# Convolution with context, top-2 routed experts, per-sample mixing, quantized linear

A Trainium2 kernel in raw Bass, and a series of changes to it. Each change is traced through the code, then its result is given.

The kernel runs three phases over 32 groups of 128 token rows. `step1` transposes and convolves each group, adds a context row from `ctx_bc`, scores eight experts and ranks the top two; `step2` walks 71 expert blocks, where the tensor engine multiplies, the vector engine adds a row of `be_bc` and the scalar engine applies Relu; `step3` adds the pairs to `x`, mixes channels and applies a linear layer unpacked from 4-bit words. Each engine runs its own instruction stream, and the sync, scalar and gpsimd queues issue the transfers. Many buffers are small rings, and named semaphores order producers and consumers, with 16 per completed transfer and 1 per counted compute instruction.

## The inputs

The reference program's inputs, by name, type and shape:

~~~text
x: float32 [128, 32, 512]
cond_128: float32 [128, 128]
fside_S_0: float32 [32]
L0_cond_weight: float32 [32, 8, 9]
L0_cond_c_weight: float32 [32, 128]
L0_ffn_W_gate: float32 [512, 8]
L0_ffn_b_gate: float32 [8]
L0_ffn_W_e: float32 [8, 512, 512]
L0_ffn_b_e: float32 [8, 512]
L1_cond_W0: float32 [128, 128]
L1_cond_b0: float32 [128]
L1_cond_W1: float32 [128, 128]
L1_cond_b1: float32 [128]
L1_cond_W2: float32 [128, 8]
L1_cond_b2: float32 [8]
L1_cond_weight: float32 [8, 32, 32, 1]
L1_cond_bias_k: float32 [8, 32]
L1_ffn_qweight: int32 [64, 512]
L1_ffn_scales: float32 [512, 1]
L1_ffn_zeros: float32 [512, 1]
L1_ffn_bias: float32 [512]
~~~

## The kernel

This version passes the check below. Parts that the changes do not touch are left out, as marked.

~~~python
from contextlib import ExitStack
import numpy as np
import concourse.bass as bass
from concourse import mybir
F32 = mybir.dt.float32
BF16 = mybir.dt.bfloat16
F32R = mybir.dt.float32r
I32 = mybir.dt.int32
U32 = mybir.dt.uint32
ALU = mybir.AluOpType
ACT = mybir.ActivationFunctionType
AX = mybir.AxisListType
P = 128
N, C, L = 128, 32, 512
SUB = P // C
NG = N // SUB
TAPS, PAD, CG = 9, 4, 8
PH = L // P
B = 32
MH = P // B
SHIFTS = 3
KW = TAPS + 2 * (PH - 1)
E = 8
REGION = P + N * C
NT = (2 * N * C - E) // P + E
SURE = 2 * N * C // P
U = 4
XR = 4
FR = 8
DR = 8
LK = L + 2
NO_PAIR = 1 << 20
EARLY = 8
AHEAD = 4
PRIMED = 4
BLOCKS = N * C // P
RS = B + 2
RK = 2 * B + 6
def live(i, n):
    return not isinstance(i, int) or 0 <= i < n
def wait(eng, sem, value):
    if not isinstance(value, int) or value > 0:
        eng.wait_ge(sem, value)
def stepped(eng, step, first, lo, hi, last):
    assert (hi - lo) % U == 0 and lo % U == 0
    for i in range(first, lo):
        step(i, i % U)
    with eng.Fori(0, (hi - lo) // U) as k:
        base = k * U + lo
        for j in range(U):
            step(base + j, j)
    for i in range(hi, last):
        step(i, i % U)
def unrolled(step, first, last):
    for i in range(first, last):
        step(i, i % U)
def ring_count(i, j, ring):
    return (i - j % ring) * (16 // ring) + 16
def build_program(nc, x, cond, fside, conv_w, ctx_w, w_gate, b_gate, w_e, b_e,
                  w0, b0, w1, b1, w2, b2, mix_w, mix_b, qweight, scales, zeros, bias, out):
    ctx = ExitStack()
    with ctx:
        def sb(name, shape, dt=F32):
            return ctx.enter_context(nc.sbuf_tensor(name, shape, dt))
        def sem(name):
            return ctx.enter_context(nc.semaphore(name))
        def dram(name, shape):
            return nc.dram_tensor(name, shape, F32, kind="Internal").ap()
        lists_d = dram("lists_d", (E * REGION, LK))
        pairs_d = dram("pairs_d", (2 * N * C, L))
        ctx_d = dram("ctx_d", (N, C))
        mixb_d = dram("mixb_d", (2, N, C))
        mix_d = dram("mix_d", (N, C, C))
        x_g = x.rearrange("(g s) c l -> g (s c) l", s=SUB)
        out_g = out.rearrange("(g s) c l -> g (s c) l", s=SUB)
        pairs_g = pairs_d.rearrange("(g p k) n -> g p k n", p=P, k=2)
        we = sb("we", [P, E, PH, L])
        be_bc = sb("be_bc", [P, E, L])
        rows_r = sb("rows_r", [P, N * C], F32R)
        ctx_bc = rows_r[:, :].bitcast(F32)
        token_rows = rows_r[0:RK, :]
        mix_bd = sb("mix_bd", [P, NG, P])
        wq = sb("wq", [P, 4, L], F32R)
        scale_bc = sb("scale_bc", [P, L])
        zero_bc = sb("zero_bc", [P, L])
        bias_bc = sb("bias_bc", [P, L])
        xt = sb("xt", [P, XR, L])
        ring_a = sb("ring_a", [P, 2, L])
        phases = sb("phases", [P, 2, SUB, P + 2])
        lT = sb("lT", [P, AHEAD, L])
        hT = lT[:, 2:4, :]
        token_list = sb("token_list", [P, U, LK])
        htok = token_list[:, :, 0:L]
        ring_b = sb("ring_b", [P, U, L])
        orow_list = sb("orow_list", [P, 2, LK])
        orow = orow_list[:, :, 0:L]
        ident = sb("ident", [P, P])
        before = sb("before", [P, P], BF16)
        ones = sb("ones", [P, P], BF16)
        wconv = sb("wconv", [P, SHIFTS, PH, C])
# ... lines 101 to 197 left out
        bank = [ctx.enter_context(nc.psum_tensor(f"bank{i}", [P, 512], F32)) for i in range(4)]
        ps_both = ctx.enter_context(nc.psum_tensor("bank45", [P, 2, 512], F32))
        bank += [ps_both[:, 0, :], ps_both[:, 1, :]]
        bank += [ctx.enter_context(nc.psum_tensor(f"bank{i}", [P, 512], F32)) for i in (6, 7)]
# ... lines 202 to 220 left out
        mlp_in = sem("mlp_in")
        q_in = sem("q_in")
        be_in = sem("be_in")
        we_in = sem("we_in")
        x_in = [sem(f"x_in{i}") for i in range(XR)]
        dve_taps = sem("dve_taps")
        act_taps = sem("act_taps")
        wT_done = sem("wT_done")
        wconv_ready = sem("wconv_ready")
        condT_done = sem("condT_done")
        condT_ready = sem("condT_ready")
        ctx_mm = sem("ctx_mm")
        ctx_ready = sem("ctx_ready")
        ctx_out = sem("ctx_out")
        ctx_in = [sem(f"ctx_in{i}") for i in range(2)]
        deq = sem("deq")
        xT_ready = sem("xT_ready")
        ph_done = sem("ph_done")
        ph_ready = sem("ph_ready")
        conv_done = sem("conv_done")
        hT_ready = sem("hT_ready")
        tok_done = sem("tok_done")
        tok_ready = sem("tok_ready")
        logit_ready = sem("logit_ready")
        top_ready = sem("top_ready")
        topi_ready = sem("topi_ready")
        expert_ready = sem("expert_ready")
# ... lines 248 to 269 left out
        result_ready = sem("result_ready")
        result_out = [sem(f"result_out{i}") for i in range(U)]
        key_ready = sem("key_ready")
        pair_ready = sem("pair_ready")
        scatter2_go = sem("scatter2_go")
        pairs_in = [sem(f"pairs_in{i}") for i in range(FR)]
        first_in = [sem(f"first_in{i}") for i in range(PRIMED)]
        x3_in = [sem(f"x3_in{i}") for i in range(XR)]
        ya_ready = sem("ya_ready")
        y_ready = sem("y_ready")
# ... lines 280 to 285 left out
        lin_done = sem("lin_done")
        biased_done = sem("biased_done")
        colsum_done = sem("colsum_done")
        scaled_ready = sem("scaled_ready")
        out_ready = sem("out_ready")
        out_out = [sem(f"out_out{i}") for i in range(2)]
        N_CONSTS = 16
        WARM_START = 8
        N_RANK = 10
        N_NIBBLES = N_RANK + 3 + 2 + 4 * 2
        N_DEQ = N_NIBBLES + 3 + 3 + 3
        CTX_FIRST = 2 * P
        zeros_t = orow_list[:, 0, :]
        lo1, hi1 = U, NG // 2
        mlp_first = NG - 2 * U
        snap = hi1
        counted = snap - 1
        N_EARLY = 19
        lo2, hi2 = 2 * U, NT // U * U - 2 * U
        block = ctx.enter_context(nc.Block())
        def filled_by(g):
            return EARLY + E * (g + 2)
        def y_of(g):
            return htok[:, g, :] if g < PRIMED else y_t[:, g % U, :]
        def pick_taps(copy, phases_of, taps_ready):
            for t in range(SHIFTS):
                for p in phases_of:
                    k0 = PH * t - p + PH - 1
                    ins = copy(wsel[:, t * PH + p, :, :], wfull[:, :, k0:k0 + PH].rearrange("o i q -> o q i"))
                ins.then_inc(taps_ready, 1)
        @block.sync
        def _(sp):
            sp.dma_start(cond_sb[:, :], cond).then_inc(cond_in, 16)
            sp.dma_start(cw_sb[:, :], ctx_w).then_inc(cond_in, 16)
            sp.wait_ge(wfull_zero, 1)
            for s in range(C // CG):
                rows = slice(s * CG, (s + 1) * CG)
                sp.dma_start(wfull[rows, rows, PH - 1:PH - 1 + TAPS], conv_w[rows]).then_inc(convw_in, 16)
            for g in range(XR):
                sp.dma_start(xt[:, g, :], x_g[g]).then_inc(x_in[g], 16)
            sp.wait_ge(ctx_ready, 1)
            sp.dma_start(ctx_d, ctx_sb[:, :]).then_inc(ctx_out, 16)
            sp.wait_ge(ctx_out, 16)
            ctx_row = ctx_d.rearrange("(a n) c -> a (n c)", a=1)
            for i, cols in enumerate((slice(0, CTX_FIRST), slice(CTX_FIRST, N * C))):
                sp.dma_start(ctx_bc[:, cols], ctx_row[:, cols].to_broadcast((P, cols.stop - cols.start))).then_inc(ctx_in[i], 16)
            def load_we(e):
                return sp.dma_start(we[:, bass.ds(e, 1), :, :].rearrange("m a p n -> m (a p n)"),
                                    w_e[bass.ds(e, 1)].rearrange("a (m p) n -> m (a p n)", p=PH)).then_inc(we_in, 16)
            def zero_head(e):
                return sp.dma_start(lists_d[bass.ds(e * REGION, P), :], zeros_t).then_inc(head_out, 16)
            sp.wait_ge(consts, N_CONSTS)
            load_we(0)
            zero_head(0)
            with sp.Fori(0, NG // XR - 1) as k:
                for j in range(XR):
                    sp.wait_ge(xT_ready, k * XR + j + 1)
                    sp.dma_start(xt[:, j, :], x_g[bass.ds(k * XR + XR + j, 1)].rearrange("a p l -> p (a l)")).then_inc(x_in[j], 16)
                load_we(k + 1)
                zero_head(k + 1)
            sp.wait_ge(early, N_EARLY)
            for j, s in enumerate(scattered):
                sp.wait_ge(s, 32 * len(range(j, counted, U)))
            row_reg = sp.alloc_register("row_reg")
            def list_step(s, j):
                a = s + U
                if live(a, NT):
                    ja = j
                    if isinstance(a, int) and a == EARLY:
                        sp.wait_ge(head_out, 16 * E)
                        for i, scat in enumerate(scattered):
                            sp.wait_ge(scat, 32 * len(range(i, NG, U)))
                        sp.wait_ge(tab_ready, 2)
                    if isinstance(a, int) and a < EARLY:
                        sp.reg_load(row_reg, tab_early[0:1, 0, a:a + 1])
                    else:
                        sp.reg_load(row_reg, tab[0:1, bass.ds(a - EARLY, 1)])
                    row = sp.snap(row_reg, min_val=0, max_val=E * REGION - P)
                    if isinstance(a, int) and a < XR:
                        sp.wait_ge(xT_ready, NG - XR + a + 1)
                    else:
                        wait(sp, lT_ready, a - XR + 1)
                        wait(sp, pair_ready, a - XR + 1)
                    for mh in range(MH):
                        sp.dma_start(xt[mh * B:(mh + 1) * B, ja, :].rearrange("r (h n) -> r h n", h=MH),
                                     lists_d[bass.ds(row, P), mh * P:(mh + 1) * P].rearrange("(h r) n -> r h n", r=B)
                                     ).then_inc(list_in[ja], 16)
                    sp.dma_start(keys[:, ja, :], lists_d[bass.ds(row, P), L:LK]).then_inc(list_in[ja], 16)
            for s in range(-U, lo2):
                list_step(s, s % U)
            for g in range(PRIMED):
                sp.dma_start(htok[:, g, :], x_g[g]).then_inc(x3_in[g % XR], 16)
            stepped(sp, list_step, lo2, lo2, hi2 - U, NT - U)
            def load_x(a):
                sp.dma_start(xt[:, a % XR, :], x_g[a]).then_inc(x3_in[a % XR], 16)
            def load_pairs(a):
                sp.dma_start(found[:, a % FR, :, :], pairs_g[a]).then_inc(pairs_in[a % FR], 16)
            sp.wait_ge(lT_ready, NT)
            for g in range(PRIMED, PRIMED + XR):
                load_x(g)
            sp.wait_ge(exp_done, NT)
            for g in range(PRIMED, PRIMED + FR):
                if filled_by(g - 1) < NT:
                    for i, done in enumerate(result_out):
                        sp.wait_ge(done, 16 * len(range(i, min(filled_by(g), NT), U)))
                load_pairs(g)
            def row_step(g, j):
                sp.wait_ge(out_ready, g + 1)
                sp.dma_start(out_g[g], orow[:, j % 2, :]).then_inc(out_out[j % 2], 16)
                a, b = g + PRIMED + XR, g + PRIMED + FR
                if live(a, NG):
                    sp.wait_ge(ya_ready, a - XR + 1)
                    load_x(a)
                if live(b, NG):
                    sp.wait_ge(y_ready, b - FR + 1)
                    load_pairs(b)
            unrolled(row_step, 0, NG)
            for s in out_out:
                sp.wait_ge(s, 16 * (NG // 2))
        @block.gpsimd
        def _(pool):
# ... lines 407 to 454 left out
            for s in range(NT):
                pool.wait_ge(result_ready, s + 1)
                pool.wait_ge(pair_ready, s + 1)
                if s == EARLY:
                    for i, done in enumerate(result_out):
                        pool.wait_ge(done, 16 * len(range(i, EARLY, U)))
                pool.sem_inc(scatter2_go, 1)
                pool.indirect_dma_start(pairs_d, bass.IndirectOffsetOnAxis(ap=pair_i[:, s % DR:s % DR + 1], axis=0),
                                        ring_b[:, s % U, :], None, bounds_check=2 * N * C - 1,
                                        oob_is_err=False).then_inc(result_out[s % U], 16)
                for g in range(PRIMED):
                    if s == filled_by(g) + 2:
                        pool.wait_ge(deq, N_DEQ)
                        for i, done in enumerate(result_out):
                            pool.wait_ge(done, 16 * len(range(i, filled_by(g), U)))
                        wait(pool, y_ready, g - 1)
                        pool.dma_start(pairs_first[:, g % 2, :, :], pairs_g[g]).then_inc(first_in[g], 16)
        @block.scalar
        def _(act):
            act.dma_start(fs_bc[:, :], fside.rearrange("(a c) -> a c", a=1).to_broadcast((P, C))).then_inc(fs_in, 16)
            act.wait_ge(ident_ready, 2)
            act.copy(g0[:, 0:1], ident[:, 0:1])
            act.wait_ge(convw_in, 16 * (C // CG))
            pick_taps(act.copy, range(PH // 2, PH), act_taps)
            def step1(g, j):
                a = g + 1
                if live(a, NG):
                    wait(act, ph_done, a + 1)
                    wait(act, conv_done, a - 1)
                    act.copy(phases[:, (j + 1) % 2, :, 1:P + 1].rearrange("k s (h l) -> k h s l", h=MH),
                             ps_ph[:, :].rearrange("k (h s l) -> k h s l", h=MH, s=SUB)).then_inc(ph_ready, 1)
                b = g - 2
                if live(b, NG):
                    jb = (j - 2) % U
                    wait(act, expert_ready, b + 1)
                    act.copy(token_list[:, jb, L:LK],
                             expert_of[:, bass.ds(b, 1), 0:2].rearrange("p a k -> p (a k)")).then_inc(key_ready, 1)
                a = g - 1
                if live(a, NG):
                    ja = (j - 1) % U
                    wait(act, partial_ready, a + 1)
                    wait(act, scattered[ja], (a - ja) * (32 // U))
                    rows = htok[:, ja, :].rearrange("t (h b q l) -> t b q h l", h=MH, b=2, q=2)
                    for b in range(2):
                        ins = act.copy(rows[:, b, :, :, :],
                                       ps_both[:, b, 0:2 * (E + P)].rearrange("t (q n) -> t q n", q=2)[:, :, E:].rearrange("t q (h l) -> t q h l", h=MH))
                    ins.then_inc(tok_ready, 1)
                if isinstance(g, int) and g == -1:
                    act.dma_start(bg_bc[:, :], b_gate.rearrange("(a e) -> a e", a=1).to_broadcast((P, E))).then_inc(bg_in, 16)
                    act.dma_start(scale_bc[:, :], scales.rearrange("n a -> a n").to_broadcast((P, L))).then_inc(q_in, 16)
                    act.dma_start(zero_bc[:, :], zeros.rearrange("n a -> a n").to_broadcast((P, L))).then_inc(q_in, 16)
                    act.dma_start(bias_bc[:, :], bias.rearrange("(a n) -> a n", a=1).to_broadcast((P, L))).then_inc(q_in, 16)
                if isinstance(g, int) and g == lo1 - 1:
                    for r in range(8):
                        act.dma_start(words[r:P:8, :, :], qweight.rearrange("(q w) n -> w q n", q=PH)).then_inc(q_in, 16)
                    act.dma_start(be_bc[:, :, :].rearrange("p e n -> p (e n)"),
                                  b_e.rearrange("(a e) n -> a (e n)", a=1).to_broadcast((P, E * L))).then_inc(be_in, 16)
                if isinstance(g, int) and g >= mlp_first:
                    if g == mlp_first:
                        act.wait_ge(mlp_in, 16 * 8)
                        act.wait_ge(mlp_mm, 1)
                        act.activation(g0[:, :], ps_misc[:, 0:N], ACT.Gelu, bias=b0_sb[:, 0:1]).then_inc(mlp_ev, 1)
                    if g == mlp_first + 1:
                        act.wait_ge(mlp_mm, 2)
                        act.activation(g1[:, :], ps_misc[:, 0:N], ACT.Gelu, bias=b1_sb[:, 0:1]).then_inc(mlp_ev, 1)
                    if g == mlp_first + 3:
                        act.wait_ge(mlp_ev, 5)
                        act.activation(att_x[:, :], att[:, :], ACT.Exp, accum_out=att_s[:, 0:1]).then_inc(mlp_ev, 1)
            act.wait_ge(pads_ready, 2)
            stepped(act, step1, -1, lo1, hi1, NG + 2)
            act.wait_ge(mlp_mm, 7)
            def step2(s, j):
                a = s
                if live(a, NT):
                    wait(act, sum_ready, a + 1)
                    wait(act, result_out[j], (a - j) * (16 // U))
                    act.activation(ring_b[:, j, :], ring_a[:, j % 2, :], ACT.Relu, scale=0.5).then_inc(result_ready, 1)
            def store_mix():
                act.wait_ge(mlp_ev, 11)
                act.wait_ge(mixb_split, 3)
                act.dma_start(mixb_d[0], mixb_hi[:, :].bitcast(F32)).then_inc(mix_out, 16)
                act.dma_start(mixb_d[1], mixb_lo[:, :].bitcast(F32)).then_inc(mix_out, 16)
                act.dma_start(mix_d, mix_sb[:, :, :]).then_inc(mix_out, 16)
            def load_mix():
                act.wait_ge(mixbd_zero, 1)
                act.wait_ge(mix_out, 48)
                act.wait_ge(mixb_one, 1)
                for half in range(2):
                    pair = 2 * B + 2 * half
                    act.dma_start(token_rows[pair:pair + 2, :].bitcast(F32),
                                  mixb_d[half:half + 1].rearrange("a n c -> a (n c)").to_broadcast((2, N * C))).then_inc(mix_in, 16)
                for s in range(SUB):
                    rows = slice(s * C, (s + 1) * C)
                    act.dma_start(mix_bd[rows, :, rows],
                                  mix_d.rearrange("(g s) i o -> s i g o", s=SUB)[s]).then_inc(mix_in, 16)
            for s in range(lo2):
                step2(s, s % U)
                if s == 6:
                    store_mix()
            for s in range(lo2, 12):
                step2(s, s % U)
                if s == 8:
                    load_mix()
            def step3(g, j):
                if live(g, NG):
                    wait(act, terms_done, g + 1)
                    act.copy(token_rows[0:RS, g * P:(g + 1) * P], ps_terms[j % 2][0:RS, 0:P]).then_inc(thigh_ready, 1)
                a = g + 1
                if live(a, NG):
                    ja = (j + 1) % 2
                    wait(act, mixed_done, a + 1)
                    wait(act, lin_done, a - 1)
                    act.copy(high[:, ja, :], ps_mix[ja][:, :]).then_inc(high_ready, 1)
            stepped(act, step2, 12, 12, hi2, hi2)
            for s in range(hi2, NT):
                step2(s, s % U)
                if s == 60:
# ... lines 572 to 576 left out
        def _(dve):
            def transpose_x(a, ja):
                wait(dve, x_in[ja], ring_count(a, ja, XR))
                wait(dve, ph_done, a - 1)
                dve.transpose(ring_a[:, ja % 2, :].rearrange("m (h q i) -> m q h i", h=MH, q=PH),
                              xt[:, ja, :].rearrange("c (h l q) -> c q h l", h=MH, q=PH)).then_inc(xT_ready, 1)
            dve.memset(wfull[:, :, :], 0.0).then_inc(wfull_zero, 1)
            dve.wait_ge(condT_done, 2)
# ... lines 585 to 596 left out
            def deq_step(ins):
                deqs[0] += 1
                ins.then_inc(deq, 1)
                dve.wait_ge(deq, deqs[0])
            def odd_even():
                deq_step(dve.tensor_scalar(odd_i[:, :], lane_i[:, :], 1, None, ALU.bitwise_and))
                deq_step(dve.tensor_copy(odd[:, :], odd_i[:, :]))
                deq_step(dve.tensor_scalar(even[:, :], odd[:, :], -1.0, 1.0, ALU.mult, ALU.add))
            def nibble_shifts():
                dve.wait_ge(q_in, 16 * (8 + 3))
                deq_step(dve.tensor_scalar(nib_shift[:, :], lane_i[:, :], 7, None, ALU.bitwise_and))
                deq_step(dve.tensor_scalar(nib_shift[:, :], nib_shift[:, :], 2, None, ALU.logical_shift_left))
            def nibbles(first):
                nibble = orow[:, 1, :].bitcast(I32)
                for q in (first, first + 1):
                    deq_step(dve.tensor_scalar(nibble, words[:, q, :], nib_shift[:, 0:1], 15, ALU.logical_shift_right, ALU.bitwise_and))
                    deq_step(dve.tensor_copy(wq[:, q, :], nibble))
# ... lines 614 to 627 left out
            def rank_sums():
                dve.wait_ge(colsum_done, 1)
                deq_step(dve.tensor_tensor(full, ps_low[0][0:RK, :], scale_bc[0:RK, :], ALU.mult))
                deq_step(dve.scalar_tensor_tensor(full, zero_bc[0:RK, :], float(-L), full, ALU.mult, ALU.add))
                deq_step(dve.tensor_scalar(full, full, term[0:RK, 1:2], None, ALU.mult))
            def rank_rows():
                deq_step(dve.scalar_tensor_tensor(full, zero_bc[0:RK, :], term[0:RK, 0:1], full, ALU.mult, ALU.add))
                deq_step(dve.scalar_tensor_tensor(full, bias_bc[0:RK, :], term[0:RK, 2:3], full, ALU.mult, ALU.add))
                deq_step(dve.tensor_copy(full_high.bitcast(F32R), full))
            def rank_split():
                deq_step(dve.tensor_tensor(full_low, full, full_high, ALU.subtract))
                deq_step(dve.tensor_scalar(full, full_high, even[0:RK, 0:1], None, ALU.mult))
                deq_step(dve.scalar_tensor_tensor(terms_w[:, :], full_low, odd[0:RK, 0:1], full, ALU.mult, ALU.add))
# ... lines 641 to 643 left out
            def mix_softmax(step):
                if step == 3:
                    dve.wait_ge(mlp_mm, 3)
                    dve.tensor_tensor(att_n[:, :], ps_misc[:, 0:E], b2_bc[:, :], ALU.add).then_inc(mlp_ev, 1)
                    dve.wait_ge(mlp_ev, 3)
                    dve.tensor_reduce(att_m[:, :], att_n[:, :], AX.X, ALU.max).then_inc(mlp_ev, 1)
                    dve.wait_ge(mlp_ev, 4)
                    dve.tensor_scalar(att[:, :], att_n[:, :], att_m[:, 0:1], None, ALU.subtract).then_inc(mlp_ev, 1)
                if step == 4:
                    dve.wait_ge(mlp_ev, 6)
                    dve.reciprocal(att_r[:, :], att_s[:, :]).then_inc(mlp_ev, 1)
                    dve.wait_ge(mlp_ev, 7)
                    dve.tensor_scalar(att_n[:, :], att_x[:, :], att_r[:, 0:1], None, ALU.mult).then_inc(mlp_ev, 1)
                if step == 5:
                    dve.wait_ge(mlp_mm, 4)
                    dve.tensor_copy(attT[:, :], ps_misc[0:E, 0:N]).then_inc(mlp_ev, 1)
            def step1(g, j):
                a, b = g - 1, g - 2
                ja, jb = (j - 1) % U, (j - 2) % U
                if isinstance(g, int) and g in (0, 2):
                    dve.wait_ge(ctx_in[g // 2], 16)
                if isinstance(g, int) and g >= mlp_first:
                    mix_softmax(g - mlp_first)
                if live(g, NG):
                    wait(dve, conv_done, g + 1)
                    wait(dve, tok_done, g - 1)
                    dve.tensor_tensor(hT[:, j % 2, :].rearrange("m (p s o) -> m s p o", p=PH, s=SUB),
                                      ps_conv[j % 2][:, :].rearrange("m (s p o) -> m s p o", s=SUB, p=PH),
                                      ctx_bc[:, bass.ds(g * P, P)].rearrange("m (s a o) -> m s a o", s=SUB, a=1).to_broadcast((P, SUB, PH, C)),
                                      ALU.add).then_inc(hT_ready, 1)
                if live(g + 2, NG):
                    transpose_x(g + 2, (j + 2) % U)
                if live(a, NG):
                    wait(dve, tok_done, a + 1)
                    dve.tensor_reduce(partial[:, :], ps_both[:, :, 0:2 * (E + P)].rearrange("t b (q n) -> t b q n", q=2)[:, :, :, 0:E].rearrange("t b q e -> t e b q"),
                                      AX.XY, ALU.add).then_inc(partial_ready, 1)
                if live(b, NG):
                    wait(dve, rank_done, b + 1)
                    wait(dve, base_ready, b)
                    dve.tensor_tensor(rank[:, :], ps_rank[:, 0:E], base[:, :], ALU.add).then_inc(rank_ready, 1)
                if live(a, NG):
                    wait(dve, partial_ready, a + 1)
                    dve.tensor_tensor(logit[:, :], partial[:, :], bg_bc[:, :], ALU.add).then_inc(logit_ready, 1)
                if live(a, NG):
                    wait(dve, logit_ready, a + 1)
                if live(b, NG):
                    wait(dve, rank_ready, b + 1)
                    dve.tensor_tensor(base[:, :], base[:, :], ps_rank[:, E:2 * E], ALU.add).then_inc(base_ready, 1)
                if live(a, NG):
                    dve.max(top[:, :], logit[:, :]).then_inc(top_ready, 1)
                    wait(dve, top_ready, a + 1)
                if live(b, NG):
                    for k in range(2):
                        dve.scalar_tensor_tensor(picked[:, k, :], iota_e[:, :], expert_of[:, bass.ds(b, 1), 1 + k:2 + k].rearrange("p a k -> p (a k)"),
                                                 rank[:, :], ALU.is_equal, ALU.mult,
                                                 accum_out=row_of[:, bass.ds(b, 1), k:k + 1].rearrange("p a k -> p (a k)")).then_inc(row_ready, 1)
                if live(a, NG):
                    dve.max_index(topi[:, :], top[:, :], logit[:, :]).then_inc(topi_ready, 1)
                if live(b, NG):
                    wait(dve, row_ready, 2 * b + 2)
                    wait(dve, scattered[jb], (b - jb) * (32 // U))
                    dve.tensor_scalar(row_i[:, jb, :], row_of[:, bass.ds(b, 1), :].rearrange("p a k -> p (a k)"), 0.0, None, ALU.add).then_inc(rowi_ready, 1)
                if live(a, NG):
                    wait(dve, topi_ready, a + 1)
                    dve.tensor_scalar(expert_of[:, bass.ds(a, 1), 1:3].rearrange("p a k -> p (a k)"), topi[:, 0:2], 0.0, None, ALU.add).then_inc(expert_ready, 1)
                    wait(dve, expert_ready, a + 1)
                    e1, e2 = (expert_of[:, bass.ds(a, 1), 1 + k:2 + k].rearrange("p a k -> p (a k)") for k in range(2))
                    dve.tensor_scalar(chosen1[:, :], iota_e[:, :], e1, None, ALU.is_equal).then_inc(chosen1_ready, 1)
                    wait(dve, chosen1_ready, a + 1)
                    wait(dve, rank_done, a - 3)
                    dve.scalar_tensor_tensor(chosen[:, ja, :], iota_e[:, :], e2, chosen1[:, :], ALU.is_equal, ALU.add).then_inc(chosen_ready, 1)
            n_early = [0]
            def early_op(*stage):
                for ins in stage:
                    ins.then_inc(early, 1)
                n_early[0] += len(stage)
            def early_wait():
                dve.wait_ge(early, n_early[0])
# ... lines 722 to 763 left out
            def step1_late(g, j):
                step1(g, j)
                if snap <= g <= snap + 10:
                    early_table(g - snap)
            def transpose_list(a, ja):
                wait(dve, list_in[ja], (a - ja) * (80 // XR) + 80)
                wait(dve, exp_done, a - AHEAD + 1)
                dve.transpose(lT[:, ja, :].rearrange("m (p h r) -> m h p r", p=PH, h=MH),
                              xt[:, ja, :].rearrange("r (h p l) -> r h p l", h=MH, p=PH)).then_inc(lT_ready, 1)
                wait(dve, result_out[ja], 16 * ((a - DR - ja) // U + 1))
                dve.scalar_tensor_tensor(pair_i[:, a % DR:a % DR + 1], keys[:, ja, 1:2], slot_expert[:, a:a + 1],
                                         keys[:, ja, 0:1], ALU.not_equal, ALU.add).then_inc(pair_ready, 1)
            def add_bias(s, j):
                if isinstance(s, int) and s < EARLY:
                    expert = dve.value_load(tab_early[0:1, 1, s:s + 1], min_val=0, max_val=E - 1)
                else:
                    expert = dve.value_load(tab[1:2, bass.ds(s - EARLY, 1)], min_val=0, max_val=E - 1)
                wait(dve, exp_done, s + 1)
                wait(dve, result_ready, s - 1)
                dve.tensor_tensor(ring_a[:, j % 2, :], ps_exp[j % 2][:, :],
                                  be_bc[:, bass.ds(expert, 1), :].rearrange("p a n -> p (a n)"), ALU.add).then_inc(sum_ready, 1)
            stepped(dve, step1, 0, lo1, hi1, hi1)
            for g in range(hi1, NG - 2):
                step1_late(g, g % U)
            assert n_early[0] == N_EARLY
            early_wait()
            transpose_list(0, 0)
            step1(NG - 2, (NG - 2) % U)
            transpose_list(1, 1)
            step1(NG - 1, (NG - 1) % U)
            dve.wait_ge(tok_done, NG - 1)
            transpose_list(2, 2)
            step1(NG, NG % U)
            dve.wait_ge(tok_done, NG)
            transpose_list(3, 3)
            dve.wait_ge(be_in, 16)
            add_bias(0, 0)
            step1(NG + 1, (NG + 1) % U)
            add_bias(1, 1)
            n = [0]
            def then(*stage):
                for ins in stage:
                    ins.then_inc(table, 1)
                n[0] += len(stage)
                dve.wait_ge(table, n[0])
            dve.wait_ge(base_ready, NG)
            then(dve.scalar_tensor_tensor(tint[:, :], base[:, :], float(P - 1), region[:, :], ALU.add, ALU.subtract))
            then(dve.tensor_scalar(tshift[:, :], tint[:, :], 7, None, ALU.logical_shift_right))
            then(dve.tensor_tensor(late_n[:, :], tshift[:, :], early_taken[:, :], ALU.subtract))
            then(dve.tensor_tensor(least_n, late_n[:, :].rearrange("p (a e) -> p a e", a=1).to_broadcast((P, BLOCKS, E)), block_i, ALU.min),
                 dve.scalar_tensor_tensor(offs[:, :], late_n[:, :], float(-P), base[:, :], ALU.mult, ALU.add))
            then(dve.tensor_reduce(below[:, :], least_n, AX.X, ALU.add))
# ... lines 816 to 819 left out
            then(dve.tensor_scalar(prefix[:, 0, E:], late_n[:, :], block_at[:, 0:1], None, ALU.is_gt),
                 dve.scalar_tensor_tensor(least[:, :], late_n[:, :], block_at[:, 0:1], one_row[:, 0:E], ALU.min, ALU.mult, accum_out=blocks_done[:, :]))
            then(dve.tensor_tensor(prefix[:, 1, E:], prefix[:, 0, E:], prefix[:, 0, E - 1:2 * E - 1], ALU.add),
                 dve.tensor_tensor(turn[:, :], lane[:, :], blocks_done[:, :], ALU.subtract))
# ... lines 824 to 837 left out
            def copy_mix(k):
                dve.wait_ge(mlp_mm, 5 + k)
                src = ps_kernels[k][:, :].rearrange("n (o i) -> n i o", i=C)
                dve.tensor_copy(mix_sb[:, :, k * 16:k * 16 + 16], src).then_inc(mlp_ev, 1)
            def split_mix_bias():
                dve.wait_ge(mlp_mm, 7)
                dve.tensor_copy(mixb_sb[:, :], ps_misc[:, 0:C]).then_inc(mixb_split, 1)
                dve.tensor_copy(mixb_hi[:, :], ps_misc[:, 0:C]).then_inc(mixb_split, 1)
                dve.wait_ge(mixb_split, 2)
                dve.tensor_tensor(mixb_lo[:, :], mixb_sb[:, :], mixb_hi[:, :].bitcast(F32), ALU.subtract).then_inc(mixb_split, 1)
# ... lines 848 to 855 left out
            def step2(s, j):
                if live(s + AHEAD - 2, NT):
                    transpose_list(s + AHEAD - 2, (j + AHEAD - 2) % U)
                if isinstance(s, int) and s in side_work:
                    side_work[s]()
                if live(s, NT):
                    add_bias(s, j)
            def step3(g, j):
# ... lines 864 to 869 left out
                if PRIMED <= a < NG:
                    wait(dve, x3_in[ja], ring_count(a, ja, XR))
                    wait(dve, pairs_in[a % FR], (a - PRIMED) // FR * 16 + 16)
                    wait(dve, out_ready, a - 3)
                    dve.tensor_tensor(y_t[:, ja, :], xt[:, ja, :], found[:, a % FR, 0, :], ALU.add).then_inc(ya_ready, 1)
                if live(c, NG):
                    wait(dve, lin_done, c + 1)
                    scaled = ps_lin[c % U][:, :]
                    dve.tensor_tensor(scaled, scaled, scale_bc[:, :], ALU.mult).then_inc(scaled_ready, 1)
                if PRIMED <= a < NG:
                    wait(dve, ya_ready, a + 1)
                    wait(dve, terms_done, a - FR + 1)
                    dve.scalar_tensor_tensor(y_t[:, ja, :], y_t[:, ja, :], 1.0, found[:, a % FR, 1, :], ALU.mult, ALU.add,
                                             accum_out=ysum[:, a % FR:a % FR + 1]).then_inc(y_ready, 1)
                if live(g, NG):
                    wait(dve, thigh_ready, g + 1)
# ... lines 886 to 891 left out
            def first_y(g):
                def add_pairs():
                    dve.wait_ge(x3_in[g % XR], 16)
                    dve.wait_ge(first_in[g], 16)
                    dve.tensor_tensor(htok[:, g, :], htok[:, g, :], pairs_first[:, g % 2, 0, :], ALU.add).then_inc(ya_ready, 1)
                    dve.wait_ge(ya_ready, g + 1)
                    dve.scalar_tensor_tensor(htok[:, g, :], htok[:, g, :], 1.0, pairs_first[:, g % 2, 1, :], ALU.mult, ALU.add,
                                             accum_out=ysum[:, g:g + 1]).then_inc(y_ready, 1)
                return add_pairs
            def first_low():
                dve.wait_ge(mix_in, 16 * (2 + SUB))
                step3(-1, U - 1)
            side_work = {6: split_mix_bias, 9: rank_masks, 10: odd_even, 11: nibble_shifts, 12: lambda: nibbles(0), 13: lambda: nibbles(2),
# ... lines 905 to 911 left out
        def _(pe):
            def warm_up(times):
                for _ in range(times):
                    pe.transpose(bank[0][:, 0:P], ident[:, :], ident[:, :])
            def transpose_phases(a, ja):
                wait(pe, xT_ready, a + 1)
                wait(pe, ph_ready, a)
                for h in range(MH):
                    mm = pe.transpose(ps_ph[:, h * P:(h + 1) * P], ring_a[:, ja % 2, h * P:(h + 1) * P], ident[:, :])
                mm.then_inc(ph_done, 1)
# ... lines 922 to 955 left out
            def count_ranks(a, ja):
                wait(pe, chosen_ready, a + 1)
                wait(pe, base_ready, a)
                pe.matmul(ps_rank[:, 0:E], before[:, :], chosen[:, ja, :], start=True, stop=True)
                pe.matmul(ps_rank[:, E:2 * E], ones[:, :], chosen[:, ja, :], start=True, stop=True).then_inc(rank_done, 1)
# ... lines 961 to 972 left out
            def step1(g, j):
                if live(g, NG):
                    wait(pe, ph_ready, g + 1)
                    wait(pe, hT_ready, g - 1)
                    if isinstance(g, int) and g == 0:
                        pe.wait_ge(wconv_ready, SHIFTS)
                    for s in range(SUB):
                        for t in range(SHIFTS):
                            mm = pe.matmul(ps_conv[j % 2][:, s * P:(s + 1) * P], phases[:, j % 2, s, t:t + P],
                                           wconv[:, t, :, :].rearrange("k p o -> k (p o)"),
                                           start=(t == 0), stop=(t == SHIFTS - 1))
                    mm.then_inc(conv_done, 1)
                if live(g + 1, NG):
                    transpose_phases(g + 1, j + 1)
                for_rank = (count_ranks, g - 2, (j - 2) % U)
                for_gate = (gate_and_rows, g - 1, (j - 1) % U)
                last = isinstance(g, int) and g == NG
                for part, a, ja in (for_gate, for_rank) if last else (for_rank, for_gate):
                    if live(a, NG):
                        part(a, ja)
                if isinstance(g, int) and g >= mlp_first:
                    mix_layers(g - mlp_first)
# ... lines 995 to 1007 left out
            def step2(s, j):
                if isinstance(s, int) and s >= SURE:
                    in_use = pe.value_load(tab[2:3, s - EARLY:s - EARLY + 1], min_val=0, max_val=1)
                    with pe.If(in_use > 0):
                        product(s, j)
                    with pe.Else():
                        pe.wait_ge(exp_done, s)
                        pe.wait_ge(lT_ready, s + 1)
                        pe.sem_inc(exp_done, 1)
                else:
                    product(s, j)
                if isinstance(s, int) and s == 15:
                    pe.wait_ge(deq, N_NIBBLES)
                    for q in range(PH):
                        mm = pe.matmul(ps_low[0][0:RK, :], ones_r[:, :], wq[:, q, :], start=(q == 0), stop=(q == 3))
                    mm.then_inc(colsum_done, 1)
# ... lines 1024 to 1034 left out
            pe.transpose(ps_misc[0:3, 256:256 + P], tab_f[:, :], ident[:, :]).then_inc(tab_done, 1)
            pe.matmul(ps_misc[:, 256 + P:256 + 2 * P], tab_f[:, 1:2].to_broadcast((P, P)), ident[:, :], start=True, stop=True).then_inc(tab_done, 1)
            for s in range(5, EARLY):
                product(s, s % U)
# ... lines 1039 to 1046 left out
            def sum_terms(a):
                wait(pe, tlow_ready, a - 1)
                pe.matmul(ps_terms[a % 2][0:RS, 0:P], ysum[:, a % FR:a % FR + 1].to_broadcast((P, RS)),
                          mix_bd[:, a, :], start=True, stop=True).then_inc(terms_done, 1)
            def step3(g, j):
# ... lines 1052 to 1054 left out
                if live(g, NG):
                    wait(pe, high_ready, g + 1)
                    wait(pe, out_ready, g - 3)
                    if g == 2:
                        pe.wait_ge(sum_ready, NT)
                    for q in range(PH):
                        pe.matmul(ps_lin[j][:, :], high[:, j % 2, q * P:(q + 1) * P], wq[:, q, :],
# ... lines 1062 to 1076 left out
            for s in range(hi2 - U, NT):
                step2(s, s % U)
                if s == 58:
                    pe.wait_ge(mix_in, 16 * (2 + SUB))
                    pe.wait_ge(deq, N_DEQ)
                    mix_group(0)
# ... lines 1083 to 1087 left out
_INS = ['x', 'cond_128', 'fside_S_0', 'L0_cond_weight', 'L0_cond_c_weight', 'L0_ffn_W_gate', 'L0_ffn_b_gate',
# ... lines 1089 to 1091 left out
def kernel(**inputs):
# ... lines 1093 to 1096 left out
    for name in _INS:
        a = np.ascontiguousarray(inputs[name])
        arrays[f"in_{name}"] = a
        args.append(nc.dram_tensor(f"in_{name}", a.shape, mybir.dt.from_np(a.dtype), kind="ExternalInput").ap())
    result = nc.dram_tensor("out", (N, C, L), F32, kind="ExternalOutput").ap()
# ... lines 1102 to 1105 left out
~~~

## The check

Each version is built for the chip and then run in the instruction-level simulator with its race detector on. The run must end, and the outputs must be finite and agree with the reference within bounds. A version can fail by a data race (a PSUM bank conflict among them), a semaphore race, a deadlock, NaN or inf, wrong values, a read of memory that it has not written, or a refusal by the build. The simulator fills memory that was never written with NaN and refuses most reads of bytes that still belong to an earlier tile.

## Change 1, to the kernel above

~~~diff
--- before.py
+++ after.py
@@ -295,6 +295,7 @@
         N_NIBBLES = N_RANK + 3 + 2 + 4 * 2
         N_DEQ = N_NIBBLES + 3 + 3 + 3
         CTX_FIRST = 2 * P
+        CTX_PIECE = U * P
         zeros_t = orow_list[:, 0, :]
         lo1, hi1 = U, NG // 2
         mlp_first = NG - 2 * U
@@ -327,7 +328,7 @@
             sp.dma_start(ctx_d, ctx_sb[:, :]).then_inc(ctx_out, 16)
             sp.wait_ge(ctx_out, 16)
             ctx_row = ctx_d.rearrange("(a n) c -> a (n c)", a=1)
-            for i, cols in enumerate((slice(0, CTX_FIRST), slice(CTX_FIRST, N * C))):
+            for i, cols in enumerate((slice(0, CTX_FIRST), slice(CTX_FIRST, CTX_PIECE))):
                 sp.dma_start(ctx_bc[:, cols], ctx_row[:, cols].to_broadcast((P, cols.stop - cols.start))).then_inc(ctx_in[i], 16)
             def load_we(e):
                 return sp.dma_start(we[:, bass.ds(e, 1), :, :].rearrange("m a p n -> m (a p n)"),
@@ -338,6 +339,9 @@
             load_we(0)
             zero_head(0)
             with sp.Fori(0, NG // XR - 1) as k:
+                cols = bass.ds(k * CTX_PIECE + CTX_PIECE, CTX_PIECE)
+                sp.wait_ge(xT_ready, k * XR + 1)
+                sp.dma_start(ctx_bc[:, cols], ctx_row[:, cols].to_broadcast((P, CTX_PIECE))).then_inc(ctx_in[1], 16)
                 for j in range(XR):
                     sp.wait_ge(xT_ready, k * XR + j + 1)
                     sp.dma_start(xt[:, j, :], x_g[bass.ds(k * XR + XR + j, 1)].rearrange("a p l -> p (a l)")).then_inc(x_in[j], 16)
@@ -501,14 +505,10 @@
                     ins.then_inc(tok_ready, 1)
                 if isinstance(g, int) and g == -1:
                     act.dma_start(bg_bc[:, :], b_gate.rearrange("(a e) -> a e", a=1).to_broadcast((P, E))).then_inc(bg_in, 16)
-                    act.dma_start(scale_bc[:, :], scales.rearrange("n a -> a n").to_broadcast((P, L))).then_inc(q_in, 16)
-                    act.dma_start(zero_bc[:, :], zeros.rearrange("n a -> a n").to_broadcast((P, L))).then_inc(q_in, 16)
-                    act.dma_start(bias_bc[:, :], bias.rearrange("(a n) -> a n", a=1).to_broadcast((P, L))).then_inc(q_in, 16)
-                if isinstance(g, int) and g == lo1 - 1:
-                    for r in range(8):
-                        act.dma_start(words[r:P:8, :, :], qweight.rearrange("(q w) n -> w q n", q=PH)).then_inc(q_in, 16)
-                    act.dma_start(be_bc[:, :, :].rearrange("p e n -> p (e n)"),
-                                  b_e.rearrange("(a e) n -> a (e n)", a=1).to_broadcast((P, E * L))).then_inc(be_in, 16)
+                if isinstance(g, int) and hi1 + 2 <= g < hi1 + 6:
+                    e = slice((g - hi1 - 2) * 2, (g - hi1 - 2) * 2 + 2)
+                    act.dma_start(be_bc[:, e, :].rearrange("p e n -> p (e n)"),
+                                  b_e[e].rearrange("(a e) n -> a (e n)", a=1).to_broadcast((P, 2 * L))).then_inc(be_in, 16)
                 if isinstance(g, int) and g >= mlp_first:
                     if g == mlp_first:
                         act.wait_ge(mlp_in, 16 * 8)
@@ -549,6 +549,13 @@
                                   mix_d.rearrange("(g s) i o -> s i g o", s=SUB)[s]).then_inc(mix_in, 16)
             for s in range(lo2):
                 step2(s, s % U)
+                act.dma_start(words[s:P:8, :, :], qweight.rearrange("(q w) n -> w q n", q=PH)).then_inc(q_in, 16)
+                if s == 1:
+                    act.dma_start(scale_bc[:, :], scales.rearrange("n a -> a n").to_broadcast((P, L))).then_inc(q_in, 16)
+                if s == 3:
+                    act.dma_start(zero_bc[:, :], zeros.rearrange("n a -> a n").to_broadcast((P, L))).then_inc(q_in, 16)
+                if s == 5:
+                    act.dma_start(bias_bc[:, :], bias.rearrange("(a n) -> a n", a=1).to_broadcast((P, L))).then_inc(q_in, 16)
                 if s == 6:
                     store_mix()
             for s in range(lo2, 12):
@@ -662,6 +669,8 @@
                 ja, jb = (j - 1) % U, (j - 2) % U
                 if isinstance(g, int) and g in (0, 2):
                     dve.wait_ge(ctx_in[g // 2], 16)
+                elif j == 0 and live(g, NG):
+                    wait(dve, ctx_in[1], g * (16 // U) + 16)
                 if isinstance(g, int) and g >= mlp_first:
                     mix_softmax(g - mlp_first)
                 if live(g, NG):
@@ -796,7 +805,7 @@
             step1(NG, NG % U)
             dve.wait_ge(tok_done, NG)
             transpose_list(3, 3)
-            dve.wait_ge(be_in, 16)
+            dve.wait_ge(be_in, 16 * 4)
             add_bias(0, 0)
             step1(NG + 1, (NG + 1) % U)
             add_bias(1, 1)
~~~

The change splits the `ctx_bc` load into pieces issued inside the sync loop, splits the `be_bc` load in four, and moves the `words`, `scale_bc`, `zero_bc` and `bias_bc` loads into the scalar engine's `step2` loop. Two things are to be checked: whether each count awaited on `ctx_in[1]` proves that the piece about to be read has landed, and whether `q_in` covers every load before `nibble_shifts` proceeds.

`ctx_in[1]` now gets 16 from the load of columns 256 to 511 and 16 from each of the seven trips of the sync loop. The vector engine awaits 16 in `step1(2)` and 32 in `step1(4)`. Trip 0 issues its piece after `sp.wait_ge(xT_ready, k * XR + 1)`, a count of 1. `step1(0)` and `step1(1)` each run a `transpose_x`, so that count is reached before `step1(2)`, and the loop does not wait for the earlier load to land.

Both transfers can therefore be in flight on one semaphore. The Trainium skill's page "DMA: Bandwidth & Descriptors" says that each engine adds its own 1 and that such transfers fill each other's count. The 16 awaited in `step1(2)` may be made up in part by piece 0 while some of the data of columns 256 to 511 is still missing.

`q_in` gets eight `words` loads for s = 0 to 7 and one more at s = 1, 3 and 5: 11 × 16 = 176, exactly `16 * (8 + 3)`. That place holds; the wait on `ctx_in[1]` does not identify its transfer.

Verdict: it fails with a semaphore race.

Result: the version failed with a semaphore race.

~~~text
SemaphoreRace: DVE (I-2571) waits for semaphore $132 ctx_in1 >= 16, which can be met by SP (I-67) (incremented it to 16) and also by SP (I-89) (incremented it to 32): on hardware the wait may pass after either.
~~~

## Change 2, to the kernel above

~~~diff
--- before.py
+++ after.py
@@ -27,6 +27,7 @@
 U = 4
 XR = 4
 FR = 8
+DEPTH = 3
 DR = 8
 LK = L + 2
 NO_PAIR = 1 << 20
@@ -232,7 +233,7 @@
         ctx_mm = sem("ctx_mm")
         ctx_ready = sem("ctx_ready")
         ctx_out = sem("ctx_out")
-        ctx_in = [sem(f"ctx_in{i}") for i in range(2)]
+        ctx_in = [sem(f"ctx_in{i}") for i in range(3)]
         deq = sem("deq")
         xT_ready = sem("xT_ready")
         ph_done = sem("ph_done")
@@ -295,6 +296,7 @@
         N_NIBBLES = N_RANK + 3 + 2 + 4 * 2
         N_DEQ = N_NIBBLES + 3 + 3 + 3
         CTX_FIRST = 2 * P
+        CTX_PIECE = U * P
         zeros_t = orow_list[:, 0, :]
         lo1, hi1 = U, NG // 2
         mlp_first = NG - 2 * U
@@ -338,7 +340,11 @@
             load_we(0)
             zero_head(0)
             with sp.Fori(0, NG // XR - 1) as k:
+                cols = bass.ds(k * CTX_PIECE + CTX_PIECE, CTX_PIECE)
                 for j in range(XR):
+                    if j == 2:
+                        sp.wait_ge(xT_ready, k * XR + 3)
+                        sp.dma_start(ctx_bc[:, cols], ctx_row[:, cols].to_broadcast((P, CTX_PIECE))).then_inc(ctx_in[2], 16)
                     sp.wait_ge(xT_ready, k * XR + j + 1)
                     sp.dma_start(xt[:, j, :], x_g[bass.ds(k * XR + XR + j, 1)].rearrange("a p l -> p (a l)")).then_inc(x_in[j], 16)
                 load_we(k + 1)
@@ -371,24 +377,25 @@
                                      lists_d[bass.ds(row, P), mh * P:(mh + 1) * P].rearrange("(h r) n -> r h n", r=B)
                                      ).then_inc(list_in[ja], 16)
                     sp.dma_start(keys[:, ja, :], lists_d[bass.ds(row, P), L:LK]).then_inc(list_in[ja], 16)
-            for s in range(-U, lo2):
+            for s in range(-U, 20):
                 list_step(s, s % U)
-            for g in range(PRIMED):
-                sp.dma_start(htok[:, g, :], x_g[g]).then_inc(x3_in[g % XR], 16)
-            stepped(sp, list_step, lo2, lo2, hi2 - U, NT - U)
+                if s >= 16:
+                    g = s - 16
+                    sp.dma_start(htok[:, g, :], x_g[g]).then_inc(x3_in[g % XR], 16)
+            stepped(sp, list_step, 20, 20, hi2 - U, NT - U)
             def load_x(a):
                 sp.dma_start(xt[:, a % XR, :], x_g[a]).then_inc(x3_in[a % XR], 16)
             def load_pairs(a):
                 sp.dma_start(found[:, a % FR, :, :], pairs_g[a]).then_inc(pairs_in[a % FR], 16)
             sp.wait_ge(lT_ready, NT)
-            for g in range(PRIMED, PRIMED + XR):
-                load_x(g)
+            load_x(PRIMED)
             sp.wait_ge(exp_done, NT)
-            for g in range(PRIMED, PRIMED + FR):
-                if filled_by(g - 1) < NT:
-                    for i, done in enumerate(result_out):
-                        sp.wait_ge(done, 16 * len(range(i, min(filled_by(g), NT), U)))
+            for g in range(PRIMED, PRIMED + DEPTH):
+                for i, done in enumerate(result_out):
+                    sp.wait_ge(done, 16 * len(range(i, min(filled_by(g), NT), U)))
                 load_pairs(g)
+                if g + 1 < PRIMED + DEPTH:
+                    load_x(g + 1)
             def row_step(g, j):
                 sp.wait_ge(out_ready, g + 1)
                 sp.dma_start(out_g[g], orow[:, j % 2, :]).then_inc(out_out[j % 2], 16)
@@ -662,6 +669,8 @@
                 ja, jb = (j - 1) % U, (j - 2) % U
                 if isinstance(g, int) and g in (0, 2):
                     dve.wait_ge(ctx_in[g // 2], 16)
+                elif j == 0 and live(g, NG):
+                    wait(dve, ctx_in[2], g * (16 // U))
                 if isinstance(g, int) and g >= mlp_first:
                     mix_softmax(g - mlp_first)
                 if live(g, NG):
@@ -796,7 +805,7 @@
             step1(NG, NG % U)
             dve.wait_ge(tok_done, NG)
             transpose_list(3, 3)
-            dve.wait_ge(be_in, 16)
+            dve.wait_ge(be_in, 16 * 4)
             add_bias(0, 0)
             step1(NG + 1, (NG + 1) % U)
             add_bias(1, 1)
~~~

The change adds looped `ctx_bc` piece loads on a third semaphore, reschedules the `htok`, `load_x` and `load_pairs` prefetches, and raises the `be_in` wait. Two things are to be checked: whether the issued loads reach every count awaited on `be_in`, `x3_in` and `pairs_in`, and whether the pieces written to `ctx_bc` are ordered against the `ctx_in[1]` load and the vector engine's reads.

One transfer still fills `be_bc`, adding 16 to `be_in`, while the wait before `add_bias(0, 0)` asks for 64. `load_x` is issued for 4, 5 and 6 and resumes at 8, and `load_pairs` skips 7 to 11. Group 7 needs `pairs_in[7]` at 16, but `load_pairs(15)`, the next on that semaphore, awaits `y_ready` at 8, which group 7 supplies. These counts are not reached, yet all of them are awaited after `step1(NG)`.

The load of `slice(CTX_FIRST, N * C)` still writes columns 256 to 4095. Trip 0 writes columns 512 to 1023 again once `xT_ready` is 3, reached by `transpose_x(2)` in `step1(0)`. The vector engine awaits `ctx_in[1]` only in `step1(2)`, and the loop does not await it.

The Trainium skill's page "DMA: Bandwidth & Descriptors" says that one queue orders starts, not finished writes. The two writes are unordered, and this race arises before the short counts. Both carry the same `ctx_d` bytes, so on a chip the overlap alone would not change values.

Verdict: it fails with a data race.

Result: the version failed with a data race.

~~~text
RaceCondition: Single-core race (core 0)
WRITE(rows_r) without proper synchronization with prior op WRITE(rows_r) that updates ctx_in1 to 16, but this WRITE only waited on ctx_in1 >= 0. Both are SDMA packets (numbered per (queue, engine) ring, over the whole run, in the order their producers registered them): prior is packets on HWDGE queue of SP (qSPDynamicHW) engines 0,1,2,3,4,5,6,7,8,9,10,11,12,13,14,15 (#12 on engine 0); current is packets on HWDGE queue of SP (qSPDynamicHW) engines 0,1,2,3,4,5,6,7,8,9,10,11,12,13,14,15 (#17 on engine 0): same ring (engine 0), but no packet from #12 up to (not including) #17 carries DMB or WB, an [cut]
[cut]
~~~

## Change 3, to the kernel above

~~~diff
--- before.py
+++ after.py
@@ -232,7 +232,7 @@
         ctx_mm = sem("ctx_mm")
         ctx_ready = sem("ctx_ready")
         ctx_out = sem("ctx_out")
-        ctx_in = [sem(f"ctx_in{i}") for i in range(2)]
+        ctx_in = [sem(f"ctx_in{i}") for i in range(3)]
         deq = sem("deq")
         xT_ready = sem("xT_ready")
         ph_done = sem("ph_done")
@@ -295,6 +295,7 @@
         N_NIBBLES = N_RANK + 3 + 2 + 4 * 2
         N_DEQ = N_NIBBLES + 3 + 3 + 3
         CTX_FIRST = 2 * P
+        CTX_PIECE = U * P
         zeros_t = orow_list[:, 0, :]
         lo1, hi1 = U, NG // 2
         mlp_first = NG - 2 * U
@@ -327,7 +328,7 @@
             sp.dma_start(ctx_d, ctx_sb[:, :]).then_inc(ctx_out, 16)
             sp.wait_ge(ctx_out, 16)
             ctx_row = ctx_d.rearrange("(a n) c -> a (n c)", a=1)
-            for i, cols in enumerate((slice(0, CTX_FIRST), slice(CTX_FIRST, N * C))):
+            for i, cols in enumerate((slice(0, CTX_FIRST), slice(CTX_FIRST, CTX_PIECE))):
                 sp.dma_start(ctx_bc[:, cols], ctx_row[:, cols].to_broadcast((P, cols.stop - cols.start))).then_inc(ctx_in[i], 16)
             def load_we(e):
                 return sp.dma_start(we[:, bass.ds(e, 1), :, :].rearrange("m a p n -> m (a p n)"),
@@ -338,7 +339,11 @@
             load_we(0)
             zero_head(0)
             with sp.Fori(0, NG // XR - 1) as k:
+                cols = bass.ds(k * CTX_PIECE + CTX_PIECE, CTX_PIECE)
                 for j in range(XR):
+                    if j == 2:
+                        sp.wait_ge(xT_ready, k * XR + 3)
+                        sp.dma_start(ctx_bc[:, cols], ctx_row[:, cols].to_broadcast((P, CTX_PIECE))).then_inc(ctx_in[2], 16)
                     sp.wait_ge(xT_ready, k * XR + j + 1)
                     sp.dma_start(xt[:, j, :], x_g[bass.ds(k * XR + XR + j, 1)].rearrange("a p l -> p (a l)")).then_inc(x_in[j], 16)
                 load_we(k + 1)
@@ -501,14 +506,10 @@
                     ins.then_inc(tok_ready, 1)
                 if isinstance(g, int) and g == -1:
                     act.dma_start(bg_bc[:, :], b_gate.rearrange("(a e) -> a e", a=1).to_broadcast((P, E))).then_inc(bg_in, 16)
-                    act.dma_start(scale_bc[:, :], scales.rearrange("n a -> a n").to_broadcast((P, L))).then_inc(q_in, 16)
-                    act.dma_start(zero_bc[:, :], zeros.rearrange("n a -> a n").to_broadcast((P, L))).then_inc(q_in, 16)
-                    act.dma_start(bias_bc[:, :], bias.rearrange("(a n) -> a n", a=1).to_broadcast((P, L))).then_inc(q_in, 16)
-                if isinstance(g, int) and g == lo1 - 1:
-                    for r in range(8):
-                        act.dma_start(words[r:P:8, :, :], qweight.rearrange("(q w) n -> w q n", q=PH)).then_inc(q_in, 16)
-                    act.dma_start(be_bc[:, :, :].rearrange("p e n -> p (e n)"),
-                                  b_e.rearrange("(a e) n -> a (e n)", a=1).to_broadcast((P, E * L))).then_inc(be_in, 16)
+                if isinstance(g, int) and hi1 + 2 <= g < hi1 + 6:
+                    e = slice((g - hi1 - 2) * 2, (g - hi1 - 2) * 2 + 2)
+                    act.dma_start(be_bc[:, e, :].rearrange("p e n -> p (e n)"),
+                                  b_e[e].rearrange("(a e) n -> a (e n)", a=1).to_broadcast((P, 2 * L))).then_inc(be_in, 16)
                 if isinstance(g, int) and g >= mlp_first:
                     if g == mlp_first:
                         act.wait_ge(mlp_in, 16 * 8)
@@ -549,6 +550,13 @@
                                   mix_d.rearrange("(g s) i o -> s i g o", s=SUB)[s]).then_inc(mix_in, 16)
             for s in range(lo2):
                 step2(s, s % U)
+                act.dma_start(words[s:P:8, :, :], qweight.rearrange("(q w) n -> w q n", q=PH)).then_inc(q_in, 16)
+                if s == 1:
+                    act.dma_start(scale_bc[:, :], scales.rearrange("n a -> a n").to_broadcast((P, L))).then_inc(q_in, 16)
+                if s == 3:
+                    act.dma_start(zero_bc[:, :], zeros.rearrange("n a -> a n").to_broadcast((P, L))).then_inc(q_in, 16)
+                if s == 5:
+                    act.dma_start(bias_bc[:, :], bias.rearrange("(a n) -> a n", a=1).to_broadcast((P, L))).then_inc(q_in, 16)
                 if s == 6:
                     store_mix()
             for s in range(lo2, 12):
@@ -662,6 +670,8 @@
                 ja, jb = (j - 1) % U, (j - 2) % U
                 if isinstance(g, int) and g in (0, 2):
                     dve.wait_ge(ctx_in[g // 2], 16)
+                elif j == 0 and live(g, NG):
+                    wait(dve, ctx_in[2], g * (16 // U))
                 if isinstance(g, int) and g >= mlp_first:
                     mix_softmax(g - mlp_first)
                 if live(g, NG):
@@ -796,7 +806,7 @@
             step1(NG, NG % U)
             dve.wait_ge(tok_done, NG)
             transpose_list(3, 3)
-            dve.wait_ge(be_in, 16)
+            dve.wait_ge(be_in, 16 * 4)
             add_bias(0, 0)
             step1(NG + 1, (NG + 1) % U)
             add_bias(1, 1)
~~~

The change loads `ctx_bc` in pieces from the sync loop on a third semaphore, splits the `be_bc` load in four, and moves the `q_in` loads into the scalar engine's `step2` loop. Two things are to be checked: whether each `ctx_in[2]` count proves that the piece `step1` reads has landed, and whether all eleven `q_in` loads are issued without waiting on work behind `nibble_shifts`.

Trip k of the sync loop, k = 0 to 6, loads columns 512(k+1) to 512(k+2) − 1, the context of groups 4k+4 to 4k+7, and adds 16 to `ctx_in[2]`. The vector engine awaits `g * (16 // U)` at g = 4, 8, up to 28, so 16 to 112. Piece k is issued once `xT_ready` is 4k+3, which `transpose_x(4k+2)` in `step1(4k)` gives. For k ≥ 1 that step first awaits 16k, so piece k−1 has landed. One piece is in flight at a time, and each count proves its piece. Columns 256 to 511 keep `ctx_in[1]`, awaited at g = 2.

`q_in` gets eight `words` loads and three others: 11 × 16 = 176, the full count in `nibble_shifts`. The last is issued after `step2(7)`. `nibble_shifts` runs in `step2(11)`, after `add_bias(10)` has awaited `result_ready` at 9, which the scalar engine's `step2(8)` gives. All eleven are therefore issued by then.

The four `be_bc` loads at g = 18 to 21 sum to `16 * 4`, so that wait covers all eight experts.

Verdict: it passes the check.

Result: the version passed the check.

## Change 4, on top of change 3

~~~diff
--- before.py
+++ after.py
@@ -806,7 +806,7 @@
             step1(NG, NG % U)
             dve.wait_ge(tok_done, NG)
             transpose_list(3, 3)
-            dve.wait_ge(be_in, 16 * 4)
+            dve.wait_ge(be_in, 16)
             add_bias(0, 0)
             step1(NG + 1, (NG + 1) % U)
             add_bias(1, 1)
~~~

The change lowers the vector engine's wait on `be_in` before the first `add_bias` from 64 to 16. Two things are to be checked: whether `be_in` at 16 proves that the `be_bc` rows `add_bias` selects have landed, given the four transfers that increment it, and whether any other wait orders all four transfers before the vector engine's reads of `be_bc`.

In the version it starts from, the scalar engine writes `be_bc` by four transfers, experts 0 and 1 at g = 18 up to experts 6 and 7 at g = 21. Each carries `.then_inc(be_in, 16)`, and the queue issues them without waiting in between for one to land. `add_bias(0, 0)` loads `expert` with `max_val=E - 1`, so it may select any of the eight rows. By the Trainium skill's page "DMA: Bandwidth & Descriptors", transfers in flight on one semaphore fill each other's count. A `be_in` of 16 out of 64 can thus come from the first transfer alone or from parts of all four, and the selected row may not be there.

Just above stand `dve.wait_ge(tok_done, NG)` and `transpose_list(3, 3)`, which awaits `list_in` for sync-queue loads into `xt` and `keys`; neither counts a `be_bc` transfer. The later scalar-queue transfers on `q_in` are awaited in `step2(11)`, and `mix_out` after the scalar engine's `step2(8)`, both behind `add_bias(0, 0)`. The lowered wait stands alone and can pass before all four transfers have landed.

Verdict: it fails with a semaphore race.

Result: the version failed with a semaphore race.

~~~text
SemaphoreRace: DVE (I-3520) waits for semaphore $116 be_in >= 16, which can be met by Activation (I-2101) (incremented it to 16) and also by Activation (I-2131) (incremented it to 64): on hardware the wait may pass after either.
~~~
